# A change to a kernel

A Trainium2 kernel in raw Bass. Each change is traced through the code before it is run; then its result is given, and at the end why.

## The inputs

From the reference program:

~~~python
kernel_name = 'mk_adj_ffn_d2_adj_r2_5e0f9f'
~~~

The reference program's inputs, by name, type and shape:

~~~text
x: float32 [16, 512, 128]
adj: float32 [512, 512]
L0_gnn_W: float32 [128, 128]
L0_gnn_a: float32 [256, 1]
L0_ffn_W_in: float32 [128, 644]
L0_ffn_conv_w: float32 [384, 4]
L0_ffn_conv_b: float32 [384]
L0_ffn_dt_bias: float32 [4]
L0_ffn_A_log: float32 [4]
L0_ffn_D: float32 [4]
L0_ffn_norm_w: float32 [256]
L0_ffn_W_out: float32 [256, 128]
L0_ffn_W_lin: float32 [128, 128]
L0_ffn_b_lin: float32 [128]
L1_gnn_alpha_train: float32 [512]
L1_gnn_w: float32 [128, 128]
L1_gnn_d: float32 [128]
L1_gnn_fc_in_w: float32 [128, 128]
L1_gnn_fc_in_b: float32 [128]
L1_ffn_Wr: float32 [128, 8]
L1_ffn_br: float32 [8]
L1_ffn_W1: float32 [8, 128, 128]
L1_ffn_b1: float32 [8, 128]
L1_ffn_g1: float32 [8, 128]
L1_ffn_be1: float32 [8, 128]
L1_ffn_m1: float32 [8, 128]
L1_ffn_v1: float32 [8, 128]
L1_ffn_W2: float32 [8, 128, 128]
L1_ffn_b2: float32 [8, 128]
L1_ffn_g2: float32 [8, 128]
L1_ffn_be2: float32 [8, 128]
L1_ffn_m2: float32 [8, 128]
L1_ffn_v2: float32 [8, 128]
L1_ffn_Wo: float32 [8, 128, 128]
L1_ffn_bo: float32 [8, 128]
~~~

## The kernel

This version passes the check below. Parts that the changes do not touch are left out, as marked.

~~~python
from contextlib import ExitStack
from math import comb
import concourse.bass as bass
from concourse import mybir
F32 = mybir.dt.float32
F32R = mybir.dt.float32r
ALU = mybir.AluOpType
ACT = mybir.ActivationFunctionType
P = 128
B, N, D = 16, 512, 128
T = N // P
Q = B * T
# ... lines 13 to 20 left out
def wait(eng, sem, value):
    if isinstance(value, int) and value <= 0:
        return
    eng.wait_ge(sem, value)
# ... lines 25 to 45 left out
def two_before(b):
    return not isinstance(b, int) or b >= 2
# ... lines 48 to 102 left out
def setup(nc, m, IN):
    with ExitStack() as stack:
        mem = Memory(nc, stack)
        S = mem.sem
# ... lines 107 to 130 left out
        ST = mem.sb("stats", P, Q, 6)
        bank = mem.banks("setup_bank", 8)
# ... lines 133 to 136 left out
        with nc.Block() as block:
# ... lines 138 to 149 left out
            def _(pool):
# ... lines 151 to 169 left out
                pool.wait_ge(S("stats_known"), Q)
# ... lines 171 to 174 left out
            def _(act):
# ... lines 176 to 184 left out
                act.activation(SG[:, 0, :], AL[:, :], ACT.Exp, scale=-1.0).then_inc(S("alpha_exp"), 1)
# ... lines 186 to 276 left out
            def _(dve):
# ... lines 278 to 317 left out
                def stats(g):
                    dve.wait_ge(S(f"x_loaded{g}"), 64)
                    for q in range(16 * g, 16 * g + 16):
                        dve.bn_stats(ST[:, q, :], m.X[:, q * P:(q + 1) * P]).then_inc(S("stats"), 1)
                stats(0)
                for k, (at, n) in enumerate(((2, 1), (3, 2), (5, 4))):
# ... lines 324 to 326 left out
                    stats(k + 1)
                for q in range(Q):
                    dve.wait_ge(S("stats"), q + 1)
# ... lines 330 to 337 left out
                last = [0] * 9
                for k in range(9):
                    done += 1
                    last[k] = done
                    dve.tensor_scalar(m.E[:, k, :], FRP[:, STEPS - k, :], float(comb(STEPS, k)), None,
                                      ALU.mult).then_inc(S("E_terms"), 1)
                for r in range(STEPS):
                    for k in range(STEPS - r):
                        dve.wait_ge(S("E_terms"), last[k])
                        done += 1
                        last[k] = done
# ... lines 349 to 361 left out
def attention(nc, m):
    with ExitStack() as stack:
        mem = Memory(nc, stack)
        S = mem.sem
# ... lines 366 to 381 left out
        with nc.Block() as block:
            @block.gpsimd
            def _(pool):
                over_batches(pool, lambda b, u, first, last: make_rstd(pool, m, S("stats1_kept"), b))
            @block.vector
            def _(dve):
# ... lines 388 to 427 left out
                def stats(b):
                    wait_apart(dve, S("x1"), b * T + T, m.waited)
                    wait_apart(dve, S("stats1_known"), b * T, m.waited)
                    for t in range(T):
                        dve.bn_stats(ST[:, t, :], m.X[:, bass.ds((b * T + t) * P, P)]).then_inc(S("stats1"), 1)
                def means(b):
                    wait_apart(dve, S("stats1"), b * T + T, m.waited)
                    wait_apart(dve, S("stats1_kept"), b, m.waited)
                    for t in range(T):
                        dve.bn_aggr(MVS[:, t, :], ST[:, t, :]).then_inc(S("stats1_known"), 1)
                def keep(b):
                    dve.wait_ge(S("stats1_known"), b * T + T)
                    keep_stats(dve, m, MVS, b, S("stats1_kept"))
# ... lines 441 to 444 left out
                def body(b, u, first, one_ahead, two_ahead):
# ... lines 446 to 451 left out
                    if not first:
                        stats(b - 1)
                    if one_ahead:
                        mask(b + 1, 1 - u, (2, 3))
                    if not first:
                        means(b - 1)
                    if one_ahead:
                        columns(b + 1, 1 - u)
                    if not first:
                        keep(b - 1)
# ... lines 462 to 465 left out
                stats(B - 1)
                means(B - 1)
                keep(B - 1)
# ... lines 469 to 518 left out
            def _(act):
# ... lines 520 to 530 left out
                def leaky(b, u):
                    act.wait_ge(S("cols"), b * 4 + 4)
                    wait(act, S("scored"), b * T)
                    for t in range(T):
                        act.activation(V2[:, t, :], ZM[u][:, t, :], ACT.Identity, bias=C[u][:, 4, t:t + 1], scale=LEAK)\
# ... lines 536 to 568 left out
def normalise(nc, m, name, extra):
    with ExitStack() as stack:
        mem = Memory(nc, stack)
        S = mem.sem
# ... lines 573 to 576 left out
        with nc.Block() as block:
# ... lines 578 to 599 left out
            def _(pe):
# ... lines 601 to 606 left out
                def body(b, u, first, last):
                    if not last:
# ... lines 609 to 615 left out
            def _(act):
                def body(b, u, first, last):
# ... lines 618 to 624 left out
            def _(sp):
                def body(b, u, first, last):
# ... lines 627 to 632 left out
def mamba_steps(nc, m, mem, H, HTS):
    S = mem.sem
    RAW = mem.sb("dt_raw", P, Q, HEADS)
    EX = mem.sb("dt_exp", P, Q, HEADS)
    U = mem.sb("dt_one_plus", P, Q, HEADS)
    R = mem.sb("dt_recip", P, Q, HEADS)
    LN = mem.sb("dt_ln", P, Q, HEADS)
    b_dt = mem.banks("dt_b", 2)
    b_sum = mem.banks("dt_b_sum", 3)
    wide = [P, Q, HEADS]
# ... lines 643 to 657 left out
    AR = mem.sb("dt_abs", P, Q, HEADS)
# ... lines 659 to 684 left out
    def pe_end(e):
        e.wait_ge(S("dA_ready"), 1)
        for k, mask in enumerate((m.LE, m.GT, m.ONES)):
            e.matmul(b_sum[k][:, 0:Q * HEADS], mask[:, :], flat(m.DA[:, :, :]), start=True, stop=True)\
             .then_inc(S("dA_sums"), 1)
    def act_end(act):
# ... lines 691 to 693 left out
        act.activation(EX[:, :, :], AR[:, :, :], ACT.Exp, scale=-1.0).then_inc(S("dt_exp"), 1)
        act.wait_ge(S("dt_one_plus"), 1)
        act.activation(LN[:, :, :], U[:, :, :], ACT.Ln).then_inc(S("dt_ln"), 1)
        for k, dst in enumerate((m.EA, m.DD, m.CD)):
            act.wait_ge(S("dA_sums"), k + 1)
            act.activation(dst[:, :, :], b_sum[k][:, 0:Q * HEADS].rearrange("p (q h) -> p q h", h=HEADS), ACT.Exp)\
               .then_inc(S("decays"), 1)
    def pool(e, b, u, first, last):
# ... lines 702 to 708 left out
def mamba(nc, m):
    with ExitStack() as stack:
        mem = Memory(nc, stack)
        S = mem.sem
# ... lines 713 to 720 left out
        CM = [mem.sb(f"mb_cb{k}", P, P) for k in range(2)]
        XDT = [mem.sb(f"mb_xdt{k}", P, INNER) for k in range(2)]
        XW = [mem.sb(f"mb_xw{k}", P, INNER) for k in range(2)]
        XD = [mem.sb(f"mb_xd{k}", P, INNER) for k in range(2)]
        SS = [mem.sb(f"mb_state{c}", STATE, INNER) for c in range(1, T)]
        Y = [mem.sb(f"mb_y{k}", P, INNER) for k in range(2)]
        YT = [mem.sb(f"mb_yt{k}", P, 2, P) for k in range(2)]
        SQ = mem.sb("mb_square", P, INNER)
        RS = [mem.sb(f"mb_rms{k}", P, 2) for k in range(2)]
        ST = mem.sb("mb_stats", P, T, 6)
        MVS = mem.sb("mb_mean_var", P, T, 2)
        b_pj = mem.banks("mb_b_proj", 2)
        b_x, = mem.banks("mb_b_x", 1)
        b_seg, = mem.banks("mb_b_seg", 1)
        b_cs, = mem.banks("mb_b_cs", 1)
        b_y, = mem.banks("mb_b_y", 1)
        b_yt, = mem.banks("mb_b_yt", 1)
        b_o, = mem.banks("mb_b_o", 1)
        def heads(ap, n=HEADS):
            return ap.rearrange("p (h d) -> p h d", h=n)
        def over_heads(ap, b, c, width=HD, parts=P):
            return ap[0:parts, bass.ds(b * T + c, 1), :].rearrange("p q h -> p (q h)").unsqueeze(2)\
                .broadcast_to([parts, HEADS, width])
        def after(b, u, c, chunks=1):
            return (b, u, c + chunks) if c + chunks < T else (b + 1, 1 - u, c + chunks - T)
        def before(b, u, c):
            return (b, u, c - 1) if c else (b - 1, 1 - u, T - 1)
        def slot(u, k):
            return (5 * u + k) % 2
        with nc.Block() as block:
            @block.sync
            def _(sp):
                def load(b, u):
                    wait_apart(sp, S("z_product"), 2 * (b - 1), m.waited)
                    sp.dma_start(HB[u][:, :], m.HT[:, bass.ds(b * N, N)]).then_inc(S(f"ht_loaded{u}"), 16)
                def body(b, u, first, last):
                    if not last:
                        load(b + 1, 1 - u)
                    wait_apart(sp, S("xbc_ready"), 3 * b + 3, m.waited)
                    wait_apart(sp, S("outputs"), T * (b - 1), m.waited)
                    sp.dma_start(CT[u][:, :], XC[u][STATE:2 * STATE, 2, :]).then_inc(S(f"c_moved{u}"), 16)
                load(0, 0)
                over_batches(sp, body)
                for u in range(2):
                    sp.wait_ge(S(f"c_moved{u}"), 16 * B // 2)
                    sp.wait_ge(S(f"ht_loaded{u}"), 16 * B // 2)
            @block.tensor
            def _(pe):
                def project(b, u, k):
                    if k == 0:
                        pe.wait_ge(S(f"ht_loaded{u}"), (b - u) * 8 + 16)
                    if k == 0:
                        wait(pe, S("z_ready"), 2 * b - 1)
                    elif k == 1:
                        wait(pe, S("z_ready"), 2 * b)
                    else:
                        pe.wait_ge(S("conv_ready"), 3 * b + k - 1)
                    bank = b_pj[slot(u, k)]
                    if k < 3:
                        pe.matmul(bank[:, :], m.WIN[:, 256 + 128 * k:384 + 128 * k], HB[u][:, :],
                                  start=True, stop=True).then_inc(S("xbc_product"), 1)
                    else:
                        for t in range(2):
                            c = 2 * (k - 3) + t
                            mm = pe.matmul(bank[:, INNER * t:INNER * t + INNER], HB[u][:, c * P:(c + 1) * P],
                                           m.WIN[:, 0:INNER], start=True, stop=True)
                        mm.then_inc(S("z_product"), 1)
                def scores(b, u, c):
                    k = c % 2
                    at = slice(c * P, (c + 1) * P)
                    if c == 0:
                        pe.wait_ge(S("xbc_ready"), 3 * b + 3)
                    wait(pe, S("xh_ready"), T * b + c)
                    for g in range(2):
                        pe.transpose(b_x[:, g * P:(g + 1) * P], XC[u][:, g, at], m.IDENT[:, :])
                    pe.transpose(b_x[:, 256:320], XC[u][0:STATE, 2, at], m.IDENT[0:STATE, 0:STATE])\
                      .then_inc(S("x_turned"), 1)
                    pe.wait_ge(S("seg_rhs"), T * b + c + 1)
                    wait(pe, S("seg_exp"), T * b + c)
                    pe.matmul(b_seg[:, :], m.GT[:, :], SR[k][:, :, :].rearrange("p h l -> p (h l)"),
# ... lines 801 to 807 stand in the diff
                def outputs(b, u, c):
                    k = c % 2
                    q = T * b + c
                    pe.wait_ge(S("m_ready"), q + 1)
                    pe.wait_ge(S("x_scaled"), 3 * q + 2)
                    wait(pe, S("y_summed"), q)
                    for h in range(HEADS):
                        mm = pe.matmul(b_y[:, HD * h:HD * h + HD], ES[k][:, h, :], XDT[k][:, HD * h:HD * h + HD],
                                       start=True, stop=True)
                    if c:
                        pe.wait_ge(S("states_done"), q)
                        mm = pe.matmul(b_y[:, INNER:2 * INNER], CT[u][:, c * P:(c + 1) * P], SS[c - 1][:, :],
                                       start=True, stop=True)
                    mm.then_inc(S("outputs"), 1)
                    if c < T - 1:
                        wait(pe, S("states_done"), q)
                        pe.matmul(b_cs[0:STATE, 256:512], XH[k][:, 256:320], XW[k][:, :], start=True, stop=True)\
                          .then_inc(S("state_products"), 1)
                def turn_y(b, u, c):
                    k = c % 2
                    q = T * b + c
                    pe.wait_ge(S("y_ready"), q + 1)
                    wait(pe, S("yt_ready"), q)
                    for g in range(2):
                        mm = pe.transpose(b_yt[:, g * P:(g + 1) * P], Y[k][:, g * P:(g + 1) * P], m.IDENT[:, :])
                    mm.then_inc(S("y_turned"), 1)
                def finish(b, u, c):
                    k = c % 2
# ... lines 836 to 842 stand in the diff
                for k in range(5):
                    project(0, 0, k)
                scores(0, 0, 0)
                def body(b, u, first, last):
                    for c in range(T):
                        if c < T - 1:
                            if not last:
                                project(b + 1, 1 - u, c)
                            scores(b, u, c + 1)
# ... lines 852 to 863 stand in the diff
            @block.scalar
            def _(act):
                def tap(b, u, g):
                    act.wait_ge(S("xbc_product"), 3 * b + g + 1)
                    wait(act, S("xbc_ready"), 3 * (b - 1))
                    act.activation(CV[u][:, g, :], b_pj[slot(u, g)][:, :], ACT.Identity, bias=m.CB[:, g:g + 1],
                                   scale=m.CW[:, g, 3:4]).then_inc(S("tap_ready"), 1)
                def gate(b, u, k):
                    act.wait_ge(S("z_product"), 2 * b + k + 1)
                    wait(act, S("y_ready"), T * (b - 1))
                    act.activation(ZS[u][:, 2 * k:2 * k + 2, :], b_pj[slot(u, 3 + k)][:, :].rearrange("p (t n) -> p t n", t=2),
                                   ACT.Silu).then_inc(S("z_ready"), 1)
                def silu(b, u, g):
                    act.wait_ge(S("conv_ready"), 3 * b + g + 1)
                    wait(act, S("outputs"), T * (b - 1))
                    act.activation(XC[u][:, g, :], CV[u][:, g, :], ACT.Silu).then_inc(S("xbc_ready"), 1)
                def scores(b, u, c):
                    k = c % 2
                    q = T * b + c
                    act.wait_ge(S("x_turned"), q + 1)
                    wait(act, S("x_scaled"), 3 * (q - 1))
                    wait(act, S("outputs"), q - 1)
                    wait(act, S("state_products"), 3 * b + (c - 1 if c else 0))
                    act.activation(XH[k][:, :], b_x[:, 0:320], ACT.Copy).then_inc(S("xh_ready"), 1)
                    act.wait_ge(S("seg_sums"), q + 1)
                    act.activation(ES[k][:, :, :], b_seg[:, :].rearrange("p (h l) -> p h l", h=HEADS), ACT.Exp)\
                       .then_inc(S("seg_exp"), 1)
                def finish(b, u, c):
                    k = c % 2
                    q = T * b + c
                    act.wait_ge(S("y_ready"), q + 1)
                    wait(act, S("rms_ready"), q - 1)
                    wait(act, S("squared"), q)
                    act.activation(SQ[:, :], Y[k][:, :], ACT.Square, accum_out=RS[k][:, 0:1]).then_inc(S("squared"), 1)
                    act.wait_ge(S("y_turned"), q + 1)
                    wait(act, S("out_product"), q - 1)
                    act.activation(YT[k][:, :, :], b_yt[:, 0:256].rearrange("p (g l) -> p g l", g=2), ACT.Copy)\
                       .then_inc(S("yt_ready"), 1)
                for g in range(3):
                    tap(0, 0, g)
                for k in range(2):
                    gate(0, 0, k)
                for g in range(3):
                    silu(0, 0, g)
                scores(0, 0, 0)
                def body(b, u, first, last):
                    for c in range(T):
                        if c < T - 1:
# ... lines 912 to 927 stand in the diff
            def _(pool):
                def rhs(b, u, c):
                    k = c % 2
                    wait_apart(pool, S("seg_sums"), T * b + c - 1, m.waited)
                    pool.tensor_tensor(SR[k][:, :, :], m.LE[:, :].unsqueeze(1).broadcast_to([P, HEADS, P]),
                                       over_heads(m.DA, b, c, P), ALU.mult).then_inc(S("seg_rhs"), 1)
                def scale(b, u, c):
                    k = c % 2
                    q = T * b + c
                    wait(pool, S("outputs"), q - 1)
                    wait(pool, S("state_products"), 3 * b + (c - 1 if c else 0))
                    wait(pool, S("y_ready"), q - 1)
                    wait_apart(pool, S("xh_ready"), q + 1, m.waited)
                    xh = heads(XH[k][:, 0:INNER])
                    pool.tensor_tensor(heads(XDT[k][:, :]), xh, over_heads(m.DTS, b, c), ALU.mult).then_inc(S("x_scaled"), 1)
                    pool.tensor_tensor(heads(XW[k][:, :]), xh, over_heads(m.DD, b, c), ALU.mult).then_inc(S("x_scaled"), 1)
                    pool.tensor_tensor(heads(XD[k][:, :]), xh, m.DH[:, :].unsqueeze(2).broadcast_to([P, HEADS, HD]),
                                       ALU.mult).then_inc(S("x_scaled"), 1)
                def rms(b, u, c):
                    k = c % 2
                    q = T * b + c
                    pool.wait_ge(S("squared"), q + 1)
                    wait_apart(pool, S("x2"), q - 1, m.waited)
                    pool.tensor_scalar(RS[k][:, 1:2], RS[k][:, 0:1], 1.0 / INNER, LN_EPS, ALU.mult, ALU.add)\
                        .then_inc(S("mean_square"), 1)
                    pool.wait_ge(S("mean_square"), q + 1)
                    pool.tensor_tensor(RS[k][:, 1:2], RS[k][:, 1:2], m.MHALF[:, 0:1], ALU.pow).then_inc(S("rms_ready"), 1)
                rhs(0, 0, 0)
                rhs(0, 0, 1)
                scale(0, 0, 0)
                def body(b, u, first, last):
# ... lines 959 to 968 stand in the diff
                rms(B - 1, 1, T - 1)
                make_rstd(pool, m, S("stats_kept"), B - 2)
                make_rstd(pool, m, S("stats_kept"), B - 1)
            @block.vector
            def _(dve):
                def tap(b, u, g, back):
                    if back == 1:
                        dve.wait_ge(S("tap_ready"), 3 * b + g + 1)
                    else:
                        dve.wait_ge(S("taps"), (3 * b + g) * 2 + back - 1)
                    dst = CV[u][:, g, back:N]
                    op = dve.scalar_tensor_tensor(out=dst, in0=b_pj[slot(u, g)][:, 0:N - back],
                                                  scalar=m.CW[:, g, 3 - back:4 - back], in1=dst,
                                                  op0=ALU.mult, op1=ALU.add)
                    op.then_inc(S("taps") if back < TAPS - 1 else S("conv_ready"), 1)
                def mask_cb(b, u, c):
                    q = T * b + c
                    dve.wait_ge(S("cb_product"), q + 1)
                    wait(dve, S("m_ready"), q - 1)
                    dve.tensor_tensor(CM[c % 2][:, :], b_o[:, 256:384], m.LE[:, :], ALU.mult).then_inc(S("cb_masked"), 1)
                def weigh_cb(b, u, c):
                    k = c % 2
                    q = T * b + c
                    dve.wait_ge(S("cb_masked"), q + 1)
                    dve.wait_ge(S("seg_exp"), q + 1)
                    dve.tensor_tensor(ES[k][:, :, :], ES[k][:, :, :], CM[k][:, :].unsqueeze(1).broadcast_to([P, HEADS, P]),
                                      ALU.mult).then_inc(S("m_ready"), 1)
                def decay(b, c):
                    wait_apart(dve, S("states_done"), T * b + c, m.waited)
                    dve.tensor_tensor(heads(SS[c][:, :]), heads(SS[c - 1][:, :]), over_heads(m.CD, b, c, parts=STATE),
                                      ALU.mult).then_inc(S("decayed"), 1)
                def state(b, c):
                    if c == T - 1:
                        dve.sem_inc(S("states_done"), 1)
                        return
                    dve.wait_ge(S("state_products"), 3 * b + c + 1)
                    new = SS[c][:, :]
                    if c == 0:
                        wait(dve, S("outputs"), T * b - 2)
                        dve.tensor_copy(new, b_cs[0:STATE, 256:512]).then_inc(S("states_done"), 1)
                        return
                    dve.wait_ge(S("decayed"), 2 * b + c)
                    dve.tensor_tensor(new, new, b_cs[0:STATE, 256:512], ALU.add).then_inc(S("states_done"), 1)
                def add_off(b, u, c):
                    q = T * b + c
                    k = c % 2
                    wait_apart(dve, S("outputs"), q + 1, m.waited)
                    wait_apart(dve, S("x_scaled"), 3 * q + 3, m.waited)
                    for h in range(HEADS):
                        at = slice(HD * h, HD * h + HD)
                        dve.scalar_tensor_tensor(out=XD[k][:, at], in0=b_y[:, INNER + HD * h:INNER + HD * h + HD],
                                                 scalar=m.EA[:, bass.ds(q, 1), h], in1=XD[k][:, at], op0=ALU.mult,
                                                 op1=ALU.add).then_inc(S("off_added"), 1)
                def add_diagonal(b, u, c):
                    k = c % 2
                    q = T * b + c
                    dve.wait_ge(S("outputs"), q + 1)
                    dve.wait_ge(S("x_scaled"), 3 * q + 3)
                    if c:
                        dve.wait_ge(S("off_added"), HEADS * (3 * b + c))
                    wait(dve, S("squared"), q - 1)
                    wait(dve, S("y_turned"), q - 1)
                    dve.tensor_tensor(Y[k][:, :], b_y[:, 0:INNER], XD[k][:, :], ALU.add).then_inc(S("y_summed"), 1)
                def gate(b, u, c):
                    q = T * b + c
                    y = Y[c % 2][:, :]
                    dve.wait_ge(S("y_summed"), q + 1)
                    if c % 2 == 0:
                        dve.wait_ge(S("z_ready"), 2 * b + c // 2 + 1)
                    dve.tensor_tensor(y, y, ZS[u][:, c, :], ALU.mult).then_inc(S("y_ready"), 1)
                def finish(b, u, c):
                    q = T * b + c
                    dve.wait_ge(S("out_product"), q + 1)
                    dve.wait_ge(S("rms_ready"), q + 1)
                    xq = m.X[:, bass.ds(q * P, P)]
                    dve.scalar_tensor_tensor(out=xq, in0=b_o[:, 0:P], scalar=RS[c % 2][:, 1:2], in1=xq, op0=ALU.mult,
                                             op1=ALU.add).then_inc(S("x2"), 1)
                def stats(b):
                    wait_apart(dve, S("x2"), T * b + T, m.waited)
                    wait_apart(dve, S("stats2_known"), T * b, m.waited)
                    for c in range(T):
                        dve.bn_stats(ST[:, c, :], m.X[:, bass.ds((b * T + c) * P, P)]).then_inc(S("stats2"), 1)
                def means(b):
                    wait_apart(dve, S("stats2"), T * b + T, m.waited)
                    wait_apart(dve, S("stats_kept"), b, m.waited)
                    for c in range(T):
                        dve.bn_aggr(MVS[:, c, :], ST[:, c, :]).then_inc(S("stats2_known"), 1)
                def keep(b):
                    dve.wait_ge(S("stats2_known"), T * b + T)
                    keep_stats(dve, m, MVS, b, S("stats_kept"))
                for g in range(3):
                    for back in range(1, TAPS):
                        tap(0, 0, g, back)
# ... lines 1062 to 1085 stand in the diff
                            add_off(b, u, c)
# ... lines 1087 to 1095 stand in the diff
                means(B - 1)
                keep(B - 1)
        retire(nc, mem)
def ode(nc, m):
    with ExitStack() as stack:
        mem = Memory(nc, stack)
        S = mem.sem
        def halves(name, *shape):
            return Halves(mem, name, *shape)
        L_POWERS = (m.LT, m.L2T, m.L3T, m.L6T)
        LP = [halves(f"ode_l_power{k}", P, T, N) for k in range(4)]
        ES = halves("ode_e", P, 9, 128)
        E4 = [e.rearrange("p (q k) e -> p q k e", k=3) for e in ES.at(slice(None), slice(None))]
        HTS = mem.sb("ode_h8_turned", P, N)
        V = mem.sb("ode_ones", P, T, 3)
        VT = mem.sb("ode_ones_turned", 3, N)
        GC = mem.sb("ode_const_g", P, T, 2 * P)
        GB = mem.sb("ode_const", P, N)
        H = [mem.sb(f"ode_h{u}", P, T, P) for u in range(2)]
        HS = [halves(f"ode_h{u}", P, T, P) for u in range(2)]
        ZS = halves("ode_z", P, 3, N)
        GS = halves("ode_g", P, T, 2 * P)
        ST = mem.sb("ode_stats", P, T, 6)
        MVS = mem.sb("ode_mean_var", P, T, 2)
        b_x, = mem.banks("ode_b_x", 1)
        b_z = mem.banks("ode_b_z", 2)
        b_g = mem.banks("ode_b_g", 2)
        b_ht, = mem.banks("ode_b_h8_turned", 1)
        b_h = mem.banks("ode_b_h8", 2)
        with nc.Block() as block:
            @block.gpsimd
            def _(pool):
                pool.memset(V[:, :, :], 1.0).then_inc(S("ones_ready"), 1)
                def body(b, u, first, last):
                    pool.wait_ge(S("h_high"), b + 1)
                    wait(pool, S("z_product"), 3 * (b - 1))
                    pool.tensor_tensor(HS[u].low[:, :, :], H[u][:, :, :], HS[u].seen[:, :, :], ALU.subtract)\
                        .then_inc(S("h_low"), 1)
                    wait_apart(pool, S("h_ready"), b * T + T, m.waited)
                    if first:
                        pool.wait_ge(S("const_known"), 1)
                    xb = m.X[:, bass.ds(b * N, N)]
                    pool.tensor_tensor(xb, xb, GB[:, :], ALU.add).then_inc(S("const_added"), 1)
                    if two_before(b):
                        make_rstd(pool, m, S("stats_kept"), b - 2)
                over_batches(pool, body)
                make_rstd(pool, m, S("stats_kept"), B - 2)
                make_rstd(pool, m, S("stats_kept"), B - 1)
            @block.vector
            def _(dve):
                def norm(b, u):
                    wait(dve, S("z_product"), 3 * (b - 1))
                    wait(dve, S("h_high"), b - 1)
                    wait(dve, S("h_low"), b - 1)
                    for t in range(T):
                        q = b * T + t
                        dve.tensor_scalar(H[u][:, t, :], m.X[:, bass.ds(q * P, P)], m.MV[:, bass.ds(q, 1), 0],
                                          m.RSTD[:, bass.ds(q, 1)], ALU.subtract, ALU.mult).then_inc(S("h_ready"), 1)
                def z_low(b, u):
                    wait(dve, S("h_begun"), b)
                    for k, bank in enumerate((b_x, *b_z)):
                        dve.wait_ge(S("z_high"), 3 * b + k + 1)
                        dve.tensor_tensor(ZS.low[:, k, :], bank[:, :], ZS.seen[:, k, :], ALU.subtract)\
                           .then_inc(S("z_low"), 1)
                def g_low(b, u):
                    wait(dve, S("h8"), b)
                    for k in range(2):
                        dve.wait_ge(S("g_high"), 2 * b + k + 1)
                        dve.tensor_tensor(GS.low[:, 2 * k:2 * k + 2, :], tiles(b_g[k][:, :], 2),
                                          GS.seen[:, 2 * k:2 * k + 2, :], ALU.subtract).then_inc(S("g_low"), 1)
                def update(b, u):
                    xb = m.X[:, bass.ds(b * N, N)]
                    dve.wait_ge(S("h8_turned"), b + 1)
                    dve.wait_ge(S("const_added"), b + 1)
                    dve.tensor_tensor(xb, b_h[u][:, :], xb, ALU.add).then_inc(S("x3"), 1)
                    wait_apart(dve, S("x3"), b + 1, m.waited)
                    wait_apart(dve, S("stats_kept"), b, m.waited)
                    for t in range(T):
                        dve.bn_stats(ST[:, t, :], m.X[:, bass.ds((b * T + t) * P, P)]).then_inc(S("stats3"), 1)
                    wait_apart(dve, S("stats3"), b * T + T, m.waited)
# ... lines 1176 to 1248 left out
            def _(pe):
# ... lines 1250 to 1322 left out
                def body(b, u, first, last):
                    h_from_z(b)
                    h_from_g(b, 1)
                    if not last:
                        z(b + 1, 1 - u)
                    h_from_g(b, 2)
                    if not last:
# ... lines 1330 to 1333 left out
def router(nc, m, mem, H, HTS):
    S = mem.sem
# ... lines 1336 to 1342 left out
    def pool(e, b, u, first, last):
# ... lines 1344 to 1381 left out
    def act_end(act):
# ... lines 1383 to 1386 left out
        act.activation(FT[:, :], b_f[0][:, :], ACT.Copy, scale=1.0 / B).then_inc(S("feat_ready"), 1)
# ... lines 1388 to 1422 left out
def experts(nc, m, out):
    with ExitStack() as stack:
# ... lines 1425 to 1429 left out
        S = mem.sem
# ... lines 1431 to 1449 left out
        with nc.Block() as block:
# ... lines 1451 to 1469 left out
            def _(pool):
# ... lines 1471 to 1480 left out
                def body(b, u, first, last):
                    for e in range(E):
# ... lines 1483 to 1485 left out
                        if e == 4 and not last:
# ... lines 1487 to 1490 left out
            def _(pe):
# ... lines 1492 to 1518 left out
                def body(b, u, first, last):
                    for e in range(E):
                        if not (last and e >= E - 2):
# ... lines 1522 to 1532 left out
            def _(act):
# ... lines 1534 to 1559 left out
                def body(b, u, first, last):
                    for e in range(E):
                        if not (last and e >= E - 2):
                            relu1(*ahead(b, u, e))
                        relu2(b, u, e)
                        if not (last and e >= E - 2):
# ... lines 1566 to 1568 left out
                        if e == 3 and not last:
# ... lines 1570 to 1573 left out
            def _(dve):
# ... lines 1575 to 1597 left out
                def body(b, u, first, last):
                    for e in range(E):
                        weigh_high(b, u, e)
                        if not (last and e >= E - 2):
# ... lines 1602 to 1608 left out
def build(nc, IN, out):
    with ExitStack() as stack:
# ... lines 1611 to 1614 left out
        m.X = sb("X", P, Q * P)
        m.MV = sb("mean_var", P, Q, 2)
        m.RSTD = sb("rstd", P, Q)
# ... lines 1618 to 1621 left out
        m.MHALF = sb("minus_half", P, Q)
# ... lines 1623 to 1638 left out
        with ExitStack() as to_ode:
# ... lines 1640 to 1654 left out
            with ExitStack() as in_mamba:
                sb = Memory(nc, in_mamba).sb
                m.HT = sb("mamba_HT", P, Q * P)
                m.DTS = sb("dt", P, Q, HEADS)
                m.DA = sb("dA", P, Q, HEADS)
                m.EA = sb("decay_in", P, Q, HEADS)
                m.DD = sb("dt_decay_out", P, Q, HEADS)
                m.CD = sb("chunk_decay", P, Q, HEADS)
# ... lines 1663 to 1665 left out
        m.HT = mem.sb("moe_HT", P, Q * P)
# ... lines 1667 to 1686 left out
~~~

## The check

Each version is built for the chip and then run in the instruction-level simulator with its race detector on. The run must end, and the outputs must be finite and agree with the reference within bounds. A version can fail by a data race, a semaphore race, a deadlock, NaN or inf, wrong values, a read of memory that it has not written, or a refusal by the build. The simulator fills memory that was never written with NaN and refuses most reads of bytes that still belong to an earlier tile.

## Change 1, to the kernel above

~~~diff
--- before.py
+++ after.py
@@ -801,7 +801,7 @@
                               start=True, stop=True).then_inc(S("seg_sums"), 1)
                     if c == 0:
                         pe.wait_ge(S(f"c_moved{u}"), (b - u) * 8 + 16)
-                    wait(pe, S("x2"), T * b + c - 2)
+                    wait(pe, S("x2"), T * b + c - (2 if c else 1))
                     wait(pe, S("cb_masked"), T * b + c)
                     pe.matmul(b_o[:, 256:384], XC[u][0:STATE, 2, at], CT[u][:, at], start=True, stop=True)\
                       .then_inc(S("cb_product"), 1)
@@ -836,7 +836,7 @@
                     q = T * b + c
                     pe.wait_ge(S("yt_ready"), q + 1)
                     wait(pe, S("x2"), q)
-                    pe.wait_ge(S("cb_masked"), min(q + 3, Q) if isinstance(q, int) else q + 3)
+                    pe.wait_ge(S("cb_masked"), q + (2 if c == T - 2 else min(3, Q - q) if isinstance(q, int) else 3))
                     for g in range(2):
                         mm = pe.matmul(b_o[:, 0:P], YT[k][:, g, :], m.WF[:, g, :], start=(g == 0), stop=(g == 1))
                     mm.then_inc(S("out_product"), 1)
@@ -852,12 +852,13 @@
                         elif not last:
                             project(b + 1, 1 - u, 3)
                             project(b + 1, 1 - u, 4)
-                            scores(b + 1, 1 - u, 0)
                         if not (first and c == 0):
                             turn_y(*before(b, u, c))
                         outputs(b, u, c)
                         if not (first and c == 0):
                             finish(*before(b, u, c))
+                        if c == T - 1 and not last:
+                            scores(b + 1, 1 - u, 0)
                 over_batches(pe, body)
                 turn_y(B - 1, 1, T - 1)
                 finish(B - 1, 1, T - 1)
@@ -912,16 +913,14 @@
                             if not last:
                                 tap(b + 1, 1 - u, c)
                             scores(b, u, c + 1)
-                        elif not last:
+                        if not (first and c == 0):
+                            finish(*before(b, u, c))
+                        if c == T - 1 and not last:
                             for g in range(3):
                                 silu(b + 1, 1 - u, g)
                             for k in range(2):
                                 gate(b + 1, 1 - u, k)
                             scores(b + 1, 1 - u, 0)
-                        if c:
-                            finish(b, u, c - 1)
-                        elif not first:
-                            finish(b - 1, 1 - u, T - 1)
                 over_batches(act, body)
                 finish(B - 1, 1, T - 1)
             @block.gpsimd
@@ -959,10 +958,12 @@
                     for c in range(T):
                         if not (last and c + 2 >= T):
                             rhs(*after(b, u, c, 2))
-                        if not (last and c + 1 >= T):
-                            scale(*after(b, u, c))
+                        if c < T - 1:
+                            scale(b, u, c + 1)
                         if not (first and c == 0):
                             rms(*before(b, u, c))
+                        if c == T - 1 and not last:
+                            scale(b + 1, 1 - u, 0)
                         if c == 0 and two_before(b):
                             make_rstd(pool, m, S("stats_kept"), b - 2)
                 over_batches(pool, body)
@@ -1062,24 +1063,16 @@
                 mask_cb(0, 0, 0)
                 weigh_cb(0, 0, 0)
                 def body(b, u, first, last):
-                    for c in range(T):
-                        more = not (last and c == T - 1)
-                        taps = c < T - 1 and not last
-                        if more:
-                            mask_cb(*after(b, u, c))
-                        if taps:
+                    for c in range(T - 1):
+                        mask_cb(b, u, c + 1)
+                        if not last:
                             tap(b + 1, 1 - u, c, 1)
-                        if c == T - 1 and not first:
-                            stats(b - 1)
-                        if more:
-                            weigh_cb(*after(b, u, c))
-                        if taps:
+                        weigh_cb(b, u, c + 1)
+                        if not last:
                             tap(b + 1, 1 - u, c, 2)
-                        if c in (1, 2):
+                        if c:
                             decay(b, c)
-                        if c == T - 1 and not first:
-                            means(b - 1)
-                        if taps:
+                        if not last:
                             tap(b + 1, 1 - u, c, 3)
                         state(b, c)
                         if c:
@@ -1087,9 +1080,22 @@
                         if not (first and c == 0):
                             finish(*before(b, u, c))
                         add_diagonal(b, u, c)
-                        if c == T - 1 and not first:
-                            keep(b - 1)
                         gate(b, u, c)
+                    c = T - 1
+                    if not first:
+                        stats(b - 1)
+                    state(b, c)
+                    add_off(b, u, c)
+                    if not first:
+                        means(b - 1)
+                    add_diagonal(b, u, c)
+                    finish(b, u, c - 1)
+                    gate(b, u, c)
+                    if not first:
+                        keep(b - 1)
+                    if not last:
+                        mask_cb(b + 1, 1 - u, 0)
+                        weigh_cb(b + 1, 1 - u, 0)
                 over_batches(dve, body)
                 finish(B - 1, 1, T - 1)
                 stats(B - 1)
~~~

### Trace

1. The hunks, in diff order.
 - PE `scores`: the `x2` wait before the cb matmul into `b_o[:, 256:384]` becomes q-1 for c=0 and stays q-2 otherwise.
 - PE `finish`: the `cb_masked` wait becomes q+2 at c=2, else q+3 (clipped by `Q - q`).
 - PE body: `scores(b + 1, 1 - u, 0)` moves to the end of c=3.
 - ACT body: at c=3 `finish(b,2)` goes ahead of the silus, gates and next `scores`.
 - Pool body: `scale(b+1,0)` goes behind `rms(b,2)`.
 - DVE body: c=3 is peeled. `mask_cb`/`weigh_cb` of (b+1,0) go last, and `finish(b,2)` goes behind `add_diagonal(b,3)`.
 - No buffer, bank or shape is new.

2. Does each `x2` value match the last `out_product` issued before that cb matmul? All of `b_o` is one bank, so a DVE read of columns 0:128 must not overlap the PE write at 256:384.
 - The PE issues finish(b,2), q=4b+2, then scores(b+1,0), q=4b+4. The wait is `x2` >= 4b+3, which is the DVE read of finish(b,2).
 - scores(b+1,1), q=4b+5, comes before finish(b,3). It waits for 4b+3, and finish(b,2) is still the latest.
 - scores(b+1,2), q=4b+6, follows finish(b,3), q=4b+3, and waits for 4b+4.
 - The prologue gives -1 for scores(0,0), which `if isinstance(value, int) and value <= 0` skips.
 Every value is exact.

3. The converse: PE `finish` writes `b_o` columns 0:128, so every cb issued earlier must already be masked.
 - finish(b,2): cb's up to (b,3) are issued, a count of 4b+4 = q+2. That is the new value.
 - finish(b,3) runs in body b+1 after scores(b+1,1): count 4b+6 = q+3.
 - finish(b,0) runs after scores(b,2): 4b+3 = q+3. finish(b,1): 4b+4 = q+3.
 - Last batch: q=61 gives min(3,3), so 64; q=62 gives 64; q=63 gives min(3,1), so 64. There are 64 masks.
 With a register q the `c == T - 2` test uses the Python c, so no comparison on a register arises. The accumulating pair g=0,1 is contiguous on PE, so no cb `start=True` clears bits inside it, the hazard the Trainium skill's PSUM page describes.

4. Can c=3 deadlock? Take body b after c=2. Counts reached: m_ready 4b+4 and cb_masked 4b+4 (DVE c=2), y_ready 4b+3, x2 4b+2, x_scaled 12b+12.
 - PE: project(b+1,3) and (b+1,4) need conv_ready 3b+5 and 3b+6; all taps of b+1 lie in DVE c=0..2. turn_y(b,2) needs y_ready 4b+3. outputs(b,3) needs m_ready 4b+4, x_scaled 12b+11, y_summed 4b+3, states_done 4b+3. All are earlier. finish(b,2) needs yt_ready 4b+3.
 - ACT finish(b,2): y_ready 4b+3, rms_ready 4b+1, y_turned 4b+3, out_product 4b+1. It proceeds and raises squared and yt_ready to 4b+3.
 - Pool: rhs(b+1,1) needs seg_sums 4b+4 from scores(b,3). rms(b,2) needs squared 4b+3, x2 4b+1.
 Correction: ACT's `rms_ready` wait is q-1 with q=4b+2, hence 4b+1, met by rms(b,0). No later event is needed.
 - DVE: add_off(b,3) needs outputs 4b+4. add_diagonal(b,3) needs off_added HEADS*(3b+3), squared 4b+2, y_turned 4b+2. finish(b,2) needs out_product 4b+3 and rms_ready 4b+3, both raised without any DVE step after it. Then gate(b,3) runs.

5. The tail of c=3 crosses five engines.
 - ACT silu(b+1,g) needs conv_ready up to 3b+6 and outputs 4b. gate needs z_product up to 2b+4 and y_ready 4b. scores(b+1,0) needs x_turned 4b+5.
 - PE scores(b+1,0) needs xbc_ready 3b+6 (those silus), xh_ready 4b+4, seg_rhs 4b+5 (Pool c=2), seg_exp 4b+4, then `c_moved`, x2 4b+3 and cb_masked 4b+4.
 - SP body b+1 issues that move after z_product 2b+2, xbc_ready 3b+6 and outputs 4b.
 - DVE has already passed finish(b,2), so x2 4b+3 is available before mask_cb(b+1,0) waits on cb_product 4b+5. weigh_cb(b+1,0) waits on seg_exp 4b+5, which follows seg_sums 4b+5.
 - Pool scale(b+1,0) needs outputs 4b+3, state_products 3b+3, y_ready 4b+3, xh_ready 4b+5.
 No engine waits here on something queued behind its own peer's wait.

6. Middle trip c=0 of body b.
 - PE: project(b+1,0) needs z_ready 2b+1. scores(b,1) needs cb_masked 4b+1 and x2 4b-1. outputs(b,0) needs m_ready 4b+1, y_summed 4b, states_done 4b. finish(b-1,3) needs cb_masked 4b+2.
 - DVE masks (b,1) first, then state(b,0) needs state_products 3b+1 from outputs(b,0), ahead of PE finish. Then DVE finish(b-1,3) needs rms_ready 4b.
 - Pool gives that after scale(b,1), which needs y_ready 4b and xh_ready 4b+2; ACT scores(b,1) precedes its finish(b-1,3).
 c=1 and c=2 have the same shape: DVE finish(b,0) feeds x2 4b+1 to scores(b,3).

7. First and last trips. For b=0, c=0 `finish`, `turn_y` and `rms` are skipped on all engines, and c=3 handles (0,2). For b=15 the ACT, PE, Pool and DVE tails are each guarded by `not last`. After the loops each engine handles chunk 63, and PE needs x2 63, given by DVE finish(15,2).

8. Reused buffers after the moves.
 - ES[0] written by ACT for (b+1,0): outputs 4b+3 covers outputs(b,2). XH[0]: x_scaled 12b+9 and state_products 3b+3.
 - CM[0]: `m_ready` 4b+3. XD[0]: y_ready 4b+3.
 - Y[1] in add_diagonal(b,3): squared and y_turned 4b+2 cover (b,1).
 - RS[0] column 1 in rms(b,2): x2 4b+1 covers finish(b,0).
 - `b_y` is rewritten by outputs(b+1,0) only after y_summed 4b+4.

9. `dve.sem_inc(S("states_done"), 1)` in state(b,3) no longer has mask/weigh of (b+1,0) ahead of it. Can it overtake state(b,2) and let outputs(b,3) through at 4b+3? gate(b,2) sits before it and waits on y_summed 4b+3, the completion of add_diagonal(b,2), queued behind state(b,2). The Trainium skill gives VectorE a strict FIFO queue, so state(b,2)'s increment precedes.

10. stats(b-1) needs x2 4b, raised in c=0. means waits on stats2 4b, and keep on stats2_known 4b. Their relative order holds. The bodies of `wait_apart` and `keep_stats` are left out.

11. Weighing: no fault was found. The riskiest new access is the cb matmul of (b+1,0) right behind finish(b,2) in bank `b_o`. `wait(pe, S("x2"), T * b + c - (2 if c else 1))` closes it, with the matching q+2 in PE `finish`. The forecast is a pass, with small doubt over the sem_inc order and unseen helpers.

Verdict before the run: it passes the check (chance of passing: 88 in 100).

### Result

The version passed the check.

## Why change 1 passed

A near version failed with a data race:

~~~text
PsumBankConflict: PSUM bank conflict (core 0): PE WRITE(mb_b_o0) and the earlier DVE READ(mb_b_o0) both use PSUM bank 7, partitions 0-31, and nothing orders them: the earlier instruction is DVE instruction #922 and engine PE is only synchronized with DVE instructions through #916.
[cut]
~~~

From that version to this one:

~~~diff
--- before.py
+++ after.py
@@ -802,5 +802,5 @@
                     if c == 0:
                         pe.wait_ge(S(f"c_moved{u}"), (b - u) * 8 + 16)
-                    wait(pe, S("x2"), T * b + c - 2)
+                    wait(pe, S("x2"), T * b + c - (2 if c else 1))
                     wait(pe, S("cb_masked"), T * b + c)
                     pe.matmul(b_o[:, 256:384], XC[u][0:STATE, 2, at], CT[u][:, at], start=True, stop=True)\
~~~

The easiest place to break is the cb matmul of (b+1,0) into `b_o[:, 256:384]`. The moved `scores(b + 1, 1 - u, 0)` now runs on PE right after `finish(b,2)`, whose product DVE `finish` reads as `in0=b_o[:, 0:P]`. The columns differ but the bank is one, and the skill's PSUM page counts a TensorE write against a VectorE read of the same bank and quadrant as a collision even at disjoint columns.

DVE `finish(b,2)` raises `x2` to 4b+3. For q = 4b+4 the line `wait(pe, S("x2"), T * b + c - (2 if c else 1))` asks for exactly 4b+3.

The near version asked for 4b+2, which only `finish(b,1)` covers. Its message fits: PE WRITE and earlier DVE READ of `mb_b_o0` in bank 7, with DVE #922 unordered and PE synchronized only through #916. That #922 is such a `finish` for some c=2 is likely; the message names no line.

In the earlier passing kernel the old wait sufficed, because `scores(b + 1, 1 - u, 0)` came before `finish(b,2)` on PE and only `finish(b,1)` was outstanding. The opposite direction is held by the `cb_masked` wait of q+2 at c=2: 4b+4 products have been issued by then.

On a chip. No chip run of this version is shown, and a pass in the simulator leaves that open.

The trace in hindsight. The forecast was right. Step 2 decided it: it matched the c=0 wait, 4b+3, to `finish(b,2)`, the line whose absence failed in the near version; step 3 covered the opposite direction. The "Correction" in step 4 alters no value: 4b+1 is given by `rms(b,0)`. Step 9 rested on FIFO order plus the `y_summed` wait, and step 10 left `wait_apart` and `keep_stats` unseen; the pass settles both for the simulator only.

To carry over. When a PE write into a shared PSUM bank is moved behind another product in that bank, recount the wait on the reader of that product and the wait in the other direction, even when the columns are disjoint.
